# A change to a kernel

A Trainium2 kernel in raw Bass. Each change is traced through the code before it is run; then its result is given, and at the end why.

## The inputs

From the reference program:

~~~python
kernel_name = 'mk_adaln_d2_jaxref_r8_f3e6c4'
~~~

The reference program's inputs, by name, type and shape:

~~~text
L0_attn_x: float32 [1, 2048, 256]
L0_attn_Wq: float32 [256, 256]
L0_attn_Wk: float32 [256, 16]
L0_attn_Wv: float32 [256, 16]
L0_attn_Wo: float32 [256, 256]
L0_attn_bo: float32 [256]
L0_ffn_gate_weight: float32 [8, 256]
L0_ffn_wi: float32 [8, 256, 1024]
L0_ffn_wo: float32 [8, 1024, 256]
L0_c: float32 [1, 256]
L0_wmod: float32 [256, 1536]
L1_attn_W_in: float32 [256, 768]
L1_attn_b_in: float32 [768]
L1_attn_W_out: float32 [256, 256]
L1_attn_b_out: float32 [256]
L1_attn_gamma: float32 [256]
L1_attn_beta: float32 [256]
L1_ffn_gate_w: float32 [8, 256]
L1_ffn_w1: float32 [8, 512, 256]
L1_ffn_w2: float32 [8, 256, 512]
L1_ffn_w3: float32 [8, 512, 256]
L1_c: float32 [1, 256]
L1_wmod: float32 [256, 1536]
~~~

## The kernel

This version passes the check below. Parts that the changes do not touch are left out, as marked.

~~~python
import concourse.bass as bass
from concourse import mybir
from contextlib import ExitStack
FP = mybir.dt.float32
BF = mybir.dt.bfloat16
U32 = mybir.dt.uint32
ALU = mybir.AluOpType
ACT = mybir.ActivationFunctionType
AX = mybir.AxisListType
P = 128
T = 2048
D = 256
NT = T // P
KH = D // P
H, HD = 16, 16
GH = 4
NG = H // GH
QC = 512
NC = T // QC
# ... lines 20 to 40 left out
def stepper(eng, sem, count):
    def step(ins):
        count[0] += 1
        ins.then_inc(sem, 1)
        eng.wait_ge(sem, count[0])
# ... lines 46 to 51 left out
        last = nc.vector.bn_stats(k.stats[:, i, :], k.x[:, i, :])
    step(last)
    for i in tiles:
        last = nc.vector.bn_aggr(k.mv[:, i, :], k.stats[:, i, :])
    step(last)
    nc.vector.tensor_scalar_add(k.var[:, TQ * q:TQ * (q + 1)], k.mv[:, TQ * q:TQ * (q + 1), 1],
                                EPS).then_inc(var_ready, 1)
def ln_tile_stats(nc, dve, step, k, i, var_ready):
    q = i // TQ
    last = nc.vector.bn_stats(k.stats[:, i, :], k.x[:, i, :])
    if i % TQ == TQ - 1:
        step(last)
        for n in range(TQ * q, TQ * (q + 1)):
            last = nc.vector.bn_aggr(k.mv[:, n, :], k.stats[:, n, :])
        step(last)
        nc.vector.tensor_scalar_add(k.var[:, TQ * q:TQ * (q + 1)], k.mv[:, TQ * q:TQ * (q + 1), 1],
                                    EPS).then_inc(var_ready, 1)
def ln_rstd(nc, pool, k, q, var_ready, rstd_ready):
    pool.wait_ge(var_ready, q + 1)
    s = slice(TQ * q, TQ * (q + 1))
    nc.gpsimd.tensor_tensor(k.rstd[:, s], k.var[:, s], k.mhalf[:, s], ALU.pow).then_inc(rstd_ready, 1)
def ln_apply(nc, dve, step, k, q, scale, shift, rstd_ready, h_ready):
    if rstd_ready is not None:
        dve.wait_ge(rstd_ready, q + 1)
    for i in range(TQ * q, TQ * (q + 1)):
        last = nc.vector.tensor_scalar(k.h[:, i, :], k.x[:, i, :], k.mv[:, i, 0:1], k.rstd[:, i:i + 1],
                                       ALU.subtract, ALU.mult)
    step(last)
    hq = quarter(k.h, q)
    step(nc.vector.tensor_tensor(hq, hq, bcast(scale, TQ), ALU.mult))
    nc.vector.tensor_tensor(hq, hq, bcast(shift, TQ), ALU.add).then_inc(h_ready, 1)
def ln_bias(nc, dve, k, q, rstd_ready, bias_ready):
    if rstd_ready is not None:
        dve.wait_ge(rstd_ready, q + 1)
    s = slice(TQ * q, TQ * (q + 1))
    nc.vector.scalar_tensor_tensor(k.nbias[:, s], k.mv[:, s, 0], -1.0, k.rstd[:, s],
                                   ALU.mult, ALU.mult).then_inc(bias_ready, 1)
def ln_normal(nc, act, k, q, bias_ready, norm_ready):
    act.wait_ge(bias_ready, q + 1)
    for i in range(TQ * q, TQ * (q + 1)):
        last = nc.scalar.activation(k.h[:, i, :], k.x[:, i, :], ACT.Identity, bias=k.nbias[:, i:i + 1],
                                    scale=k.rstd[:, i:i + 1])
    last.then_inc(norm_ready, 1)
def normal_rows(nc, k, q, h_ready):
    for i in range(TQ * q, TQ * (q + 1)):
        last = nc.vector.tensor_scalar(k.h[:, i, :], k.x[:, i, :], k.mv[:, i, 0:1], k.rstd[:, i:i + 1],
                                       ALU.subtract, ALU.mult)
    last.then_inc(h_ready, 1)
def turned_modulated(nc, k, layer, half, out, src):
    return nc.scalar.activation(out, src, ACT.Identity, bias=k.modcol[:, layer, 0, half:half + 1],
                                scale=k.modcol[:, layer, 1, half:half + 1])
def turn_columns(nc, k, layer, bank):
    for n, row in enumerate((SB, CB)):
        for half in range(KH):
            at = P * (KH * n + half)
            last = nc.tensor.transpose(bank[:, at:at + P], k.mod[:, layer, row, P * half:P * (half + 1)], k.ident[:, :])
    return last
def column_of(bank):
    return bank.rearrange("p (n c) -> p n c", c=P)[:, :, 0]
def ln_modulate(nc, dve, step, k, q, scale, shift, norm_ready, h_ready):
    dve.wait_ge(norm_ready, q + 1)
    hq = quarter(k.h, q)
    step(nc.vector.tensor_tensor(hq, hq, bcast(scale, TQ), ALU.mult))
    nc.vector.tensor_tensor(hq, hq, bcast(shift, TQ), ALU.add).then_inc(h_ready, 1)
def transpose_quarter(nc, k, src, q, banks):
    out = []
    for half in range(KH):
        for i in range(TQ):
            last = nc.tensor.transpose(banks[half][:, P * i:P * (i + 1)],
                                       src[:, TQ * q + i, P * half:P * (half + 1)], k.ident[:, :])
        out.append(last)
    return out
# ... lines 124 to 129 stand in the diff
RING = 3
# ... lines 131 to 138 stand in the diff
    chunks, pairs = [], []
    for s, (c, g) in enumerate(groups):
        rows = [(hs, qt) for hs in range(GH) for qt in range(TQ * c, TQ * (c + 1))]
        for n, (hs, qt) in enumerate(rows):
            if c >= PAIRED and n % 2 == 0:
                pairs.append([(s,) + row for row in rows[n:n + 2]])
            for ck in range(c >= PAIRED, c + 1):
                chunks.append((s, hs, qt, ck, (len(pairs) - 1, n % 2) if c >= PAIRED and ck == 1 else None))
    start = [min(u for u, (t, kt) in enumerate(units) if t == s) for s in range(len(groups))]
    upto = [sum(ch[0] <= s for ch in chunks) for s in range(len(groups))]
    NU = len(units)
    due = [(-1, PRE)] + [(start[s] - 1 - MARGIN, upto[s]) for s in range(len(groups)) if upto[s] > PRE]
    due.append((NU - 1, len(chunks)))
    issued = [0] * NU
    for (u0, n0), (u1, n1) in zip(due, due[1:]):
        for u in range(u0 + 1, u1 + 1):
            issued[u] = n0 + (n1 - n0) * (u - u0) // (u1 - u0)
    for u in range(NU - 2, -1, -1):
        issued[u] = max(issued[u], issued[u + 1] - 5)
    ready = [PRE] + issued
    order = (("A", 0), ("A", 1), ("B", 0), ("A", 2), ("B", 1), ("C", 0), ("A", 3), ("B", 2), ("C", 1), ("B", 3),
             ("C", 2), ("C", 3))
    extras = {u: [] for u in range(NU + 1)}
    for s, (c, g) in enumerate(groups):
        if (c, g) == [t for t in groups if t[0] == c][-1]:
            first = min(start[s] + TQ * (c + 1) + 2, NU - len(order) + 1) if c else NU
            for n, (kind, t) in enumerate(order):
                extras[min(first + n, NU)].append((kind, TQ * c + t))
# ... lines 167 to 176 stand in the diff
        extras[1 + n].append(("M", m))
    first_use = {}
    for n, ch in enumerate(chunks):
        if ch[4]:
            first_use.setdefault(ch[4][0], min(u for u in range(NU) if issued[u] > n))
    per_unit, halves, k = [], [], 0
    for u in range(NU + 1):
        mine = [("P", n) for n in range(ready[u], ready[u + 1])] if u < NU else []
        first = len(entries)
        entries += mine + extras[u]
        copies = []
        while k < len(pairs) and first_use[k] <= u + 1:
            copies.append(k)
            k += 1
        if u < NU:
            halves += [("E", u, 0), ("E", u, 1)] + [("K", m) for m in copies]
        per_unit.append((list(range(first, first + len(mine))), list(range(first + len(mine), len(entries))), copies))
    assert k == len(pairs)
    return groups, units, chunks, pairs, halves, start, upto, entries, len(pre), per_unit
def pieces_before(c):
    return 7 * min(c, BY_DVE) + 9 * max(0, c - BY_DVE)
def phase_front(nc, k, a, sem, sb):
    groups, units, chunks, pairs, halves, start, upto, entries, NPRE, per_unit = front_schedule()
    at = {e: r for r, e in enumerate(entries)}
    place = {e: h for h, e in enumerate(halves)}
    last_of = {c: max(s for s, (cc, g) in enumerate(groups) if cc == c) for c in range(NC)}
    NU, NS = len(units), len(groups)
    diags = {u: n for n, u in enumerate(u for u, (s, kt) in enumerate(units) if kt >= TQ * groups[s][0])}
    last_unit = {start[s + 1] - 1 if s + 1 < NS else NU - 1: s for s in range(NS)}
    NROWDMA = 4
    ctx = ExitStack()
    with ctx:
        sc = [ctx.enter_context(nc.psum_tensor(f"f_s{s}", [P, 2, QC], FP)) for s in range(2)]
        ring = [ctx.enter_context(nc.psum_tensor(f"f_r{s}", [P, QC], FP)) for s in range(RING)]
        ot = ctx.enter_context(nc.psum_tensor("f_o", [P, QC], FP))
        pj = [sc[1][:, 0, :], sc[1][:, 1, :], ot[:, :]]
        wq, wo = sb("wq", [P, KH, D]), sb("wo", [P, KH, D])
        wqd = sb("wq_by_d", [P, KH, D])
        wk1, wk, wv = sb("wk1", [P, KH, HD]), sb("wk_rep", [P, KH, P]), sb("wv", [P, KH, HD])
        bo, kpart = sb("bo", [P, D]), sb("kpart", [P, 4])
        c_col, silu_c = sb("c_col", [P, 2, KH]), sb("silu_c", [P, KH, P])
        wmod = sb("wmod", [P, KH, MODS * D])
        modcol = sb("modcol", [P, 2, KH])
        rest = sb("rest", [P, 3, QC])
        gate_mag, gate_sgn = sb("gate_mag", [P, D]), sb("gate_sgn", [P, D])
        xh = k.h[:, 0:2 * TQ, :].rearrange("p (s i) d -> p s i d", s=2)
        hT = k.h[:, 2 * TQ:4 * TQ, :].rearrange("p i d -> p (i d)").rearrange("p (s t n) -> p s t n", s=2, t=KH)
        room = sb("room", [P, 3 * KH * QC])
        parts = room[:, :].bitcast(BF).rearrange("p (c s t n) -> p c s t n", c=2, s=3, t=KH)
        ks, vaug = sb("ks", [P, T], BF), sb("vaug", [P, NT, 32])
        qs = sb("qs", [P, NC, H, QC], BF)
        minus = sb("minus", [P, 3, P], BF)
        prob = sb("prob", [P, 2, GH, QC])
        mpart = sb("mpart", [P, 2, GH, TQ, NC])
        mneg, m2, m2t = sb("mneg", [P, GH, TQ]), sb("m2", [P, 2, GH, TQ], BF), sb("m2t", [P, NS, 32], BF)
        causal, unread = sb("causal", [P, QC]), sb("unread", [P, RING, QC], BF)
        kept = k.h[:, :, :].rearrange("p i d -> p (i d)").rearrange("p (s g n) -> p s g n", s=2, g=NG)
        own = sb("oT", [P, 2, NG, QC])
        oT = [own[:, 0], own[:, 1], kept[:, 0], kept[:, 1]]
        spare = wmod[:, :, :].rearrange("p t n -> p (t n)")
        inv = sb("inv_sum", [P, 2, H])
        on = spare[:, 0:2 * D].rearrange("p (s d) -> p s d", s=2)
        onT = spare[:, 2 * D:4 * D].rearrange("p (s t n) -> p s t n", s=2, t=KH)
        x_in = [sem(f"f_x_in{c}") for c in range(NC)]
        c_in, wmod_in = sem("f_c_in"), [sem(f"f_wmod_in{n}") for n in range(2)]
        wq_in, const_in, wo_in = sem("f_wq_in"), sem("f_const_in"), sem("f_wo_in")
        half_set, ident_set, minus_set, causal_set = sem("f_half_set"), sem("f_ident_set"), sem("f_minus_set"), sem("f_causal_set")
        pool_step = sem("f_pool_step")
        wqd_ready = sem("f_wqd_ready")
        rest_done, low_done = sem("f_rest_done"), sem("f_low_done")
        silu_done, col_done, col_ready, wk_ready = sem("f_silu_done"), sem("f_col_done"), sem("f_col_ready"), sem("f_wk_ready")
        var1_ready, rstd1_ready, xh_ready = sem("f_var1_ready"), sem("f_rstd1_ready"), sem("f_xh_ready")
        tp_done, hT_ready, pj_done, part_done = sem("f_tp_done"), sem("f_hT_ready"), sem("f_pj_done"), sem("f_part_done")
        spilled = [sem(f"f_spilled{n}") for n in range(3)]
        q_in = [sem(f"f_q_in{c}") for c in range(NC)]
        q_rest = [sem(f"f_q_rest{c}") for c in range(NC)]
        ring_done, ring_used = sem("f_ring_done"), [sem(f"f_ring_used{b}") for b in range(RING)]
        gates_ready, wo_ready, bias_added = sem("f_gates_ready"), sem("f_wo_ready"), sem("f_bias_added")
        s_done, e_done, masked = sem("f_s_done"), sem("f_e_done"), sem("f_masked")
        pv_done, o_copied = sem("f_pv_done"), sem("f_o_copied")
        rows_ready, rows_in = sem("f_rows_ready"), [sem(f"f_rows_in{s}") for s in range(NS)]
        var2_ready, rstd2_ready = sem("f_var2_ready"), sem("f_rstd2_ready")
        block = ctx.enter_context(nc.Block())
        def bank(r):
            return ring[r % RING]
        def uses(r):
            return r // RING + 1
        @block.tensor
        def _(pe):
            def free(r):
                if r >= RING:
                    pe.wait_ge(ring_used[r % RING], uses(r) - 1)
            def turn(c):
                pe.wait_ge(xh_ready, c + 1)
                if c:
                    pe.wait_ge(hT_ready, 2 * c)
                for half in range(KH):
                    for i in range(TQ):
                        last = nc.tensor.transpose(sc[0][:, half, P * i:P * (i + 1)],
                                                   xh[:, c % 2, i, P * half:P * (half + 1)], k.ident[:, :])
                    last.then_inc(tp_done, 1)
            def project(c, j):
                pe.wait_ge(hT_ready, 2 * c + 2)
                if 0 < c <= BY_DVE:
                    pe.wait_ge(rest_done, 4 * (c - 1) + j + 1)
                elif c:
                    pe.wait_ge(part_done, pieces_before(c - 1) + 6 + j + 1)
                for t in range(KH):
                    w = wk[:, t, :] if j == 2 else wqd[:, t, P * j:P * (j + 1)]
                    last = nc.tensor.matmul(pj[j], w, hT[:, c % 2, t, :], start=(t == 0), stop=(t == KH - 1))
                last.then_inc(pj_done, 1)
            def take_away(c, step, j):
                pe.wait_ge(part_done, pieces_before(c) + 3 * step + j + 1)
                piece = ks[:, QC * c:QC * (c + 1)] if j == 2 else parts[:, c % 2, step, j, :]
                nc.tensor.matmul(pj[j], minus[:, 1 + step if j == 2 else 0, :], piece, start=False, stop=True,
                                 skip_group_check=True).then_inc(pj_done, 1)
            def vals(r, c):
                free(r)
                pe.wait_ge(hT_ready, 2 * c + 2)
                for i in range(TQ):
                    for t in range(KH):
                        last = nc.tensor.matmul(bank(r)[:, HD * i:HD * (i + 1)], hT[:, c % 2, t, P * i:P * (i + 1)],
                                                wv[:, t, :], start=(t == 0), stop=(t == KH - 1))
                last.then_inc(ring_done, 1)
            def mod_rows(r, n):
                free(r)
                pe.wait_ge(wmod_in[1], 16)
                for t in range(KH):
                    last = nc.tensor.matmul(bank(r)[:, 0:D], silu_c[:, t, :], wmod[:, t, D * n:D * (n + 1)],
                                            start=(t == 0), stop=(t == KH - 1))
                last.then_inc(ring_done, 1)
# ... lines 308 to 314 stand in the diff
                    q0 = P * (qt % TQ) + 32 * j
                    last = nc.tensor.matmul(dst[32 * j:32 * (j + 1), :], qs[0:KROWS, c, GH * g + hs, q0:q0 + 32],
                                            ks[0:KROWS, QC * ck:QC * ck + w], start=True, stop=True,
                                            tile_position=(0, 32 * j))
                return last
            def turn_free(h):
                if h >= 2:
                    pe.wait_ge(e_done, h - 1)
            def first_pass(r, n):
                s, hs, qt, ck, mate = chunks[n]
                c, g = groups[s]
                diag = ck == c
                w = (qt % TQ + 1) * P if diag else QC
                free(r)
                if n == 0 or chunks[n - 1][0] != s:
                    queries(s)
                maxima_product(bank(r)[:, 0:w], s, hs, qt, ck, w).then_inc(ring_done, 1)
            def out_turn(r, i):
                free(r)
                pe.wait_ge(o_copied, last_of[i // TQ] + 1)
                for g in range(NG):
                    last = nc.tensor.transpose(bank(r)[:, P * g:P * (g + 1)], oT[i // TQ][:, g, P * (i % TQ):P * (i % TQ + 1)], k.ident[:, :])
                last.then_inc(ring_done, 1)
            def norm_turn(r, i):
                free(r)
                ra = at[("A", i)]
                pe.wait_ge(ring_used[ra % RING], uses(ra))
                for t in range(KH):
                    last = nc.tensor.transpose(bank(r)[:, P * t:P * (t + 1)], on[:, i % 2, P * t:P * (t + 1)], k.ident[:, :])
                last.then_inc(ring_done, 1)
            def out_project(r, i):
                free(r)
                rb = at[("B", i)]
                pe.wait_ge(ring_used[rb % RING], uses(rb))
                pe.wait_ge(wo_ready, 2)
                for t in range(KH):
                    last = nc.tensor.matmul(bank(r)[:, 0:D], onT[:, i % 2, t, :], wo[:, t, :],
                                            start=(t == 0), stop=(t == KH - 1))
                last.then_inc(ring_done, 1)
            def entry(r):
                kind, n = entries[r]
                {"V": vals, "M": mod_rows, "P": first_pass, "A": out_turn, "B": norm_turn, "C": out_project}[kind](r, n)
            def scores(u, pair):
                s, kt = units[u]
                c, g = groups[s]
                off = max(0, kt - TQ * c) * P
                h = place[("E", u, pair)]
                turn_free(h)
                for i in range(2):
                    for j in range(4):
                        k0 = P * kt + 32 * j
                        last = nc.tensor.matmul(sc[h % 2][32 * j:32 * (j + 1), i, off:QC], ks[0:KALL, k0:k0 + 32],
                                                qs[0:KALL, c, GH * g + 2 * pair + i, off:QC],
                                                start=True, stop=True, tile_position=(0, 32 * j))
                last.then_inc(s_done, 1)
            def values(u):
                s, kt = units[u]
                c, g = groups[s]
                off = max(0, kt - TQ * c) * P
                if u in diags:
                    pe.wait_ge(masked, 2 * diags[u] + 2)
                else:
                    pe.wait_ge(e_done, place[("E", u, 1)] + 1)
                if kt == 0 and s:
                    pe.wait_ge(o_copied, s)
                for j in range(GH):
                    last = nc.tensor.matmul(ot[32 * j:32 * (j + 1), off:QC], vaug[:, kt, :],
                                            prob[:, u % 2, j, off:QC], start=(kt == 0), stop=(kt == TQ * (c + 1) - 1),
                                            tile_position=(0, 32 * j))
                last.then_inc(pv_done, 1)
            pe.wait_ge(silu_done, 1)
            pe.wait_ge(wmod_in[0], 16)
            for m in range(2):
                for half in range(KH):
                    for t in range(KH):
                        last = nc.tensor.matmul(ot[:, 2 * m + half:2 * m + half + 1],
                                                wmod[:, t, D * m + P * half:D * m + P * (half + 1)],
                                                silu_c[:, t, 0:1], start=(t == 0), stop=(t == KH - 1))
            last.then_inc(col_done, 1)
            pe.wait_ge(ident_set, 1)
            turn(0)
            pe.wait_ge(wq_in, 16 * 3)
            pe.wait_ge(wk_ready, 1)
            pe.wait_ge(wqd_ready, KH)
            pe.wait_ge(col_ready, 2)
            pe.wait_ge(minus_set, 3)
            nxt = 0
            def early(count):
                nonlocal nxt
                for r in range(nxt, nxt + count):
# ... lines 405 to 411 stand in the diff
                if c + 1 < NC:
                    turn(c + 1)
                if c >= BY_DVE:
                    for step in range(2):
# ... lines 416 to 424 stand in the diff
                if kt == 0:
                    pe.wait_ge(rows_in[s], 16 * NROWDMA)
                scores(u, 0)
                for r in mine[0:1]:
                    entry(r)
                scores(u, 1)
                for r in mine[1:3]:
                    entry(r)
                if u:
                    values(u - 1)
                for r in mine[3:] + more:
                    entry(r)
            values(NU - 1)
            for r in per_unit[NU][1]:
                entry(r)
        @block.scalar
        def _(act):
            xv = a.L0_attn_x[0, :, :].rearrange("(i p) d -> p i d", p=P)
            act.dma_start(quarter(k.x, 0), xv[:, 0:TQ, :]).then_inc(x_in[0], 16)
            act.wait_ge(c_in, 16 * 2)
            for layer, dst in enumerate((silu_c[:, :, :], k.mod[:, 1, GB, :].rearrange("p (t n) -> p t n", t=KH))):
                nc.scalar.activation(dst, last_bcast(c_col[:, layer, :], P), ACT.Silu).then_inc(silu_done, 1)
            def copy_turned(c):
                if c >= 2:
                    act.wait_ge(ring_done, at[("V", c - 2)] + 1)
                for half in range(KH):
                    act.wait_ge(tp_done, 2 * c + half + 1)
                    nc.scalar.activation(hT[:, c % 2, half, :], sc[0][:, half, :], ACT.Identity,
                                         bias=modcol[:, 0, half:half + 1], scale=modcol[:, 1, half:half + 1]).then_inc(hT_ready, 1)
            def piece(c, step, j):
                act.wait_ge(pj_done, 3 * min(c, BY_DVE) + 9 * max(0, c - BY_DVE) + 3 * step + j + 1)
                if j == 2:
                    nc.scalar.activation(ks[:, QC * c:QC * (c + 1)], pj[2], ACT.Identity, bias=kpart[:, 3:4],
                                         scale=kpart[:, 0:1]).then_inc(part_done, 1)
                else:
                    if c >= 2:
                        act.wait_ge(spilled[step], 16 * (c - 1))
                    nc.scalar.copy(parts[:, c % 2, step, j, :], pj[j]).then_inc(part_done, 1)
            def copy_mod(r, n):
                act.wait_ge(ring_done, r + 1)
                nc.scalar.copy(k.mod[:, 0, n, :], bank(r)[:, 0:D]).then_inc(ring_used[r % RING], 1)
            def copy_norm(r, i):
                act.wait_ge(ring_done, r + 1)
                nc.scalar.copy(onT[:, i % 2, :, :].rearrange("p t n -> p (t n)"),
                               bank(r)[:, 0:D]).then_inc(ring_used[r % RING], 1)
            def entry(r):
                kind, n = entries[r]
                if kind == "M":
                    copy_mod(r, n)
                if kind == "B":
                    copy_norm(r, n)
            def copy_out(s):
                c, g = groups[s]
                u = max(v for v in last_unit if last_unit[v] == s)
                act.wait_ge(pv_done, u + 1)
                nc.scalar.copy(oT[c][:, g, :], ot[:, :]).then_inc(o_copied, 1)
            act.wait_ge(wq_in, 16 * 3)
            for t in range(KH):
                nc.scalar.copy(wqd[:, t, :].rearrange("p (d h) -> p d h", d=HD),
                               wq[:, t, :].rearrange("p (h d) -> p d h", d=HD)).then_inc(wqd_ready, 1)
            act.wait_ge(col_ready, 2)
            act.wait_ge(const_in, 16 * 2)
            copy_turned(0)
            for c in range(NC):
                for j in range(3):
                    piece(c, 0, j)
                if c + 1 < NC:
                    copy_turned(c + 1)
                if c < BY_DVE:
                    for j in range(2):
                        act.wait_ge(rest_done, 4 * c + j + 1)
                        nc.scalar.copy(parts[:, c % 2, 1, j, :], rest[:, j, :]).then_inc(part_done, 1)
# ... lines 497 to 504 left out
            for r in range(NPRE):
                entry(r)
            for u, (s, kt) in enumerate(units):
# ... lines 508 to 518 left out
                for r in per_unit[u][0] + per_unit[u][1]:
                    entry(r)
            copy_out(NS - 1)
            for r in per_unit[NU][1]:
                entry(r)
        @block.vector
        def _(dve):
# ... lines 526 to 542 left out
            def have(m):
                r = at[("M", m)]
# ... lines 545 to 586 left out
            def entry(r):
                kind, n = entries[r]
                if kind == "V" and n >= BY_DVE:
                    copy_v(r, n)
                if kind == "P":
                    maxima(r, n)
                if kind == "A":
                    normalise(r, n)
                if kind == "C":
                    add_out(r, n)
# ... lines 597 to 602 left out
                nc.vector.scalar_tensor_tensor(rest[:, 2, :], kc, kpart[:, 1:2], pj[2], ALU.mult, ALU.add).then_inc(rest_done, 1)
                for j in range(2):
                    dve.wait_ge(part_done, pieces_before(c) + 3 + j + 1)
                    nc.vector.tensor_tensor(parts[:, c % 2, 2, j, :], rest[:, j, :], parts[:, c % 2, 1, j, :],
                                            ALU.subtract).then_inc(low_done, 1)
                dve.wait_ge(part_done, pieces_before(c) + 6)
                nc.vector.scalar_tensor_tensor(rest[:, 2, :], kc, kpart[:, 2:3], rest[:, 2, :], ALU.mult, ALU.add).then_inc(rest_done, 1)
            stats(0)
            dve.wait_ge(wq_in, 16 * 3)
            nc.vector.tensor_copy(wk[:, :, :].rearrange("p t (r d) -> p t r d", r=P // HD),
                                  wk1[:, :, :].unsqueeze(2).to_broadcast([P, KH, P // HD, HD])).then_inc(wk_ready, 1)
            normal(0)
            dve.wait_ge(col_done, 1)
            nc.vector.tensor_copy(modcol[:, 0, :], ot[:, 0:KH]).then_inc(col_ready, 1)
            nc.vector.tensor_scalar_add(modcol[:, 1, :], ot[:, KH:2 * KH], 1.0).then_inc(col_ready, 1)
            stats(1)
            normal(1)
            for c in range(BY_DVE):
                stats(c + 2)
                split(c)
                copy_v(at[("V", c)], c)
                normal(c + 2)
            dve.wait_ge(causal_set, 2)
            for r in range(NPRE):
                entry(r)
            for u in range(NU):
                if u == GATE_AT:
                    gate_row(GA)
                    dve.sem_inc(gates_ready, 1)
                if u == NU - 6:
                    scale_row(CB)
                    gate_row(GB)
                for r in per_unit[u][0] + per_unit[u][1]:
                    entry(r)
            for r in per_unit[NU][1]:
                entry(r)
            dve.wait_ge(rstd2_ready, NC)
        @block.sync
        def _(sp):
            for layer, col in enumerate((a.L0_c, a.L1_c)):
                sp.dma_start(c_col[:, layer, :], col.rearrange("a (t p) -> p (a t)", p=P),
                             allow_slow_non_contiguous=True).then_inc(c_in, 16)
            wm = a.L0_wmod.rearrange("(t p) n -> p t n", p=P)
            xv = a.L0_attn_x[0, :, :].rearrange("(i p) d -> p i d", p=P)
            sp.dma_start(wmod[:, :, 0:2 * D], wm[:, :, 0:2 * D]).then_inc(wmod_in[0], 16)
            for w, dst in ((a.L0_attn_Wq, wq), (a.L0_attn_Wk, wk1), (a.L0_attn_Wv, wv)):
                sp.dma_start(dst[:, :, :], w.rearrange("(t p) n -> p t n", p=P)).then_inc(wq_in, 16)
            sp.dma_start(kpart[:, :], a.kpart).then_inc(const_in, 16)
            sp.dma_start(bo[:, :], a.L0_attn_bo.partition_broadcast(P)).then_inc(const_in, 16)
            for c in range(1, NC):
                sp.dma_start(quarter(k.x, c), xv[:, TQ * c:TQ * (c + 1), :]).then_inc(x_in[c], 16)
            sp.dma_start(wmod[:, :, 2 * D:MODS * D], wm[:, :, 2 * D:MODS * D]).then_inc(wmod_in[1], 16)
            sp.dma_start(wo[:, :, :], a.L0_attn_Wo.rearrange("(t p) n -> p t n", p=P)).then_inc(wo_in, 16)
            def spill(c):
                for part in range(3):
                    if c < BY_DVE and part == 2:
                        sp.wait_ge(low_done, 2 * (c + 1))
                    else:
                        sp.wait_ge(part_done, pieces_before(c) + 3 * part + 2)
                    sp.dma_start(k.q_dram[c, part, :, :].rearrange("(t p) n -> p t n", p=P),
                                 parts[:, c % 2, part, :, :]).then_inc(spilled[part], 16)
            def load_queries(c, h0, h1, landed):
                for part in range(3):
                    sp.wait_ge(spilled[part], 16 * (c + 1))
                src = k.q_dram[c, :, :, :].rearrange("s (d h) n -> (s d) (h n)", d=HD)[:, QC * h0:QC * h1]
                dst = qs[:, c, :, :].rearrange("r h n -> r (h n)")[:, QC * h0:QC * h1]
                for row, count in ((0, 3 * HD), (3 * HD, 3 * HD), (6 * HD, HD)):
                    sp.dma_start(dst[row:row + count, :], src[0:count, :]).then_inc(landed, 16)
            def rows(s):
                c, g = groups[s]
                sp.wait_ge(rows_ready, s + 1)
                for b in range(4):
# ... lines 675 to 689 stand in the diff
                    for t in range(KH):
                        sp.dma_start(k.g_in[:, layer, t, :], w[:, P * t:P * (t + 1)].rearrange("e p -> p e")).then_inc(k.gate_in, 16)
        @block.gpsimd
        def _(pool):
            step = stepper(pool, pool_step, [0])
            nc.gpsimd.memset(k.mhalf[:, :], -0.5).then_inc(half_set, 1)
            step(nc.gpsimd.memset(k.ident[:, :], 0.0))
            nc.gpsimd.affine_select(out=k.ident[:, :], in_=k.ident[:, :], compare_op=ALU.not_equal, fill=1.0,
                                    base=0, pattern=[[-1, P]], channel_multiplier=1).then_inc(ident_set, 1)
            pool.wait_ge(half_set, 1)
            ln_rstd(nc, pool, k, 0, var1_ready, rstd1_ready)
            pool.wait_ge(ident_set, 1)
            pool.wait_ge(const_in, 16 * 2)
            nc.gpsimd.tensor_scalar(minus[:, 0, :], k.ident[:, :], -1.0, None, ALU.mult).then_inc(minus_set, 1)
            for n in range(1, 3):
                nc.gpsimd.tensor_scalar(minus[:, n, :], k.ident[:, :], kpart[:, n:n + 1], None, ALU.mult).then_inc(minus_set, 1)
            for c in range(1, NC):
                ln_rstd(nc, pool, k, c, var1_ready, rstd1_ready)
            step(nc.gpsimd.memset(vaug[:, :, HD:32], 0.0))
            nc.gpsimd.memset(vaug[:, :, HD:HD + 1], 1.0)
            nc.gpsimd.memset(k.ones_bf[:, :], 1.0).then_inc(pool_step, 1)
            nc.gpsimd.memset(causal[:, :], 0.0).then_inc(causal_set, 1)
            pool.wait_ge(causal_set, 1)
            nc.gpsimd.affine_select(out=causal[:, QC - P:QC], in_=causal[:, QC - P:QC], compare_op=ALU.is_ge, fill=NEG,
                                    base=0, pattern=[[-1, P]], channel_multiplier=1).then_inc(causal_set, 1)
            pool.wait_ge(pool_step, 3)
            nc.gpsimd.affine_select(out=k.before[:, :], in_=k.ones_bf[:, :], compare_op=ALU.is_gt, fill=0.0,
                                    base=0, pattern=[[1, P]], channel_multiplier=-1)
            done = sem("f_bias_step")
            def fold_gate():
                pool.wait_ge(gates_ready, 1)
                pool.wait_ge(wo_in, 16)
                pool.wait_ge(xh_ready, NC)
                for t in range(KH):
                    nc.gpsimd.tensor_tensor(wo[:, t, :], wo[:, t, :], k.mod[:, 0, GA, :], ALU.mult).then_inc(wo_ready, 1)
                nc.gpsimd.tensor_tensor(bo[:, :], bo[:, :], k.mod[:, 0, GA, :], ALU.mult).then_inc(done, 1)
                pool.wait_ge(done, 1)
            def add_bias(c):
                nc.gpsimd.tensor_tensor(quarter(k.x, c), quarter(k.x, c), bcast(bo[:, :], TQ), ALU.add).then_inc(bias_added, 1)
            done_order = sorted(range(NC), key=lambda c: at[("C", TQ * c + TQ - 1)])
            unit_of = {r: v for v in range(NU) for r in per_unit[v][1]}
            rstd_after = {unit_of[at[("C", TQ * c + TQ - 1)]] + 1: n for n, c in enumerate(done_order) if at[("C", TQ * c + TQ - 1)] in unit_of}
            def rstd2(n):
                c = done_order[n]
                pool.wait_ge(var2_ready, n + 1)
                s_ = slice(TQ * c, TQ * (c + 1))
                nc.gpsimd.tensor_tensor(k.rstd[:, s_], k.var[:, s_], k.mhalf[:, s_], ALU.pow).then_inc(rstd2_ready, 1)
            for u, (s, kt) in enumerate(units):
                if u == 12:
                    fold_gate()
                if u in range(13, 17):
                    add_bias(u - 13)
                if u in rstd_after:
                    rstd2(rstd_after[u])
                if u in diags:
                    off = (kt - TQ * groups[s][0]) * P
                    for pair in range(2):
                        pool.wait_ge(e_done, place[("E", u, pair)] + 1)
                        block_ = prob[:, u % 2, 2 * pair:2 * pair + 2, off:off + P]
                        nc.gpsimd.affine_select(out=block_, in_=block_, compare_op=ALU.is_ge, fill=0.0, base=0,
                                                pattern=[[0, 2], [1, P]], channel_multiplier=-1).then_inc(masked, 1)
            for n in range(len(rstd_after), NC):
                rstd2(n)
            pool.wait_ge(rstd2_ready, NC)
def load_weights0(sp, k, a, e, s):
    sp.dma_start(k.wi[:, s, :, :], a.L0_ffn_wi[e, :, :].rearrange("(t p) n -> p t n", p=P)).then_inc(k.w_in0[s], 16)
    sp.dma_start(k.wo_e[:, s, :, :], a.L0_ffn_wo[e, :, :].rearrange("(t p) n -> p t n", p=P)).then_inc(k.w_in0[s], 16)
MIX_LOADS = 8
HALVES = 6 * E
TURNED = [0, 1, 2, 3, 5, 4, 6, 7]
def raw_of(k, e):
    if e in (4, 7):
        return k.rot_t[:, :, :, :].rearrange("p i s n -> p (i s n)")[:, 0:3072]
    slot = {0: 4, 1: 5, 2: 6, 3: 7, 5: 4, 6: 7}[e]
    return k.flat1[:, 3072 * slot:3072 * (slot + 1)]
def load_raw(sp, k, a, e):
    raw = raw_of(k, e)
    for m, w in enumerate((a.L1_ffn_w1, a.L1_ffn_w3)):
# ... lines 768 to 771 left out
def half_of(k, n):
    at = 6 * TURNED[n // 6] + n % 6
    return k.flat1[:, 512 * at:512 * (at + 1)]
# ... lines 775 to 803 left out
def gather_rows0(nc, k, e):
    s = e % 2
    for r, (r0, rn) in enumerate(SLOT_TILES):
# ... lines 807 to 810 left out
def phase_first_experts(nc, k, a, sem):
    NST = len(SLOT_TILES)
    NI, RT = F0 // P, SLOT_TILES
    ctx = ExitStack()
    with ctx:
# ... lines 816 to 846 left out
        slot, taken, row = sb("slot", [P, E, NST]), sb("taken", [P, E, NST]), sb("row", [P, E, NST])
# ... lines 848 to 862 left out
        wi, wo, rows = k.wi, k.wo_e, k.rows0
# ... lines 864 to 906 left out
        def _(pe):
# ... lines 908 to 965 left out
            def transposes(i, s):
# ... lines 967 to 970 left out
                for t in range(KH):
                    for r, (r0, rn) in enumerate(RT):
                        last = nc.tensor.transpose(pt[t][:, r0:r0 + rn], rows[0:rn, s, r, P * t:P * (t + 1)],
                                                   k.ident[0:rn, 0:rn])
                last.then_inc(t_done, 1)
            def expert(i, s, more):
# ... lines 977 to 989 left out
                for r, (r0, rn) in enumerate(RT):
# ... lines 991 to 1053 left out
        def _(dve):
# ... lines 1055 to 1137 left out
            step(stt(slot[:, :, :], inv[:, 1, :, :], float(P), inv[:, 0, :, :], ALU.mult, ALU.add))
            step(ts(row[:, :, :], slot[:, :, :], -1.0, 0.0, ALU.add, ALU.max))
            nc.vector.tensor_copy(k.tok0[:, :], row[:, :, :].rearrange("p e r -> p (e r)")).then_inc(tok_ready, 1)
            step(ts(taken[:, :, :], slot[:, :, :], 0.5, None, ALU.is_gt))
# ... lines 1142 to 1172 left out
            for e in range(E):
# ... lines 1174 to 1178 left out
                for r, (r0, rn) in enumerate(RT):
# ... lines 1180 to 1188 left out
        def _(pool):
# ... lines 1190 to 1204 left out
            for e in range(E):
# ... lines 1206 to 1211 left out
                for r, (r0, rn) in enumerate(RT):
# ... lines 1213 to 1220 left out
def phase_router1(nc, k, a, sem):
    ctx = ExitStack()
    with ctx:
# ... lines 1224 to 1243 left out
        pick, slot = sb("pick", [P, 2, NT, E]), sb("slot", [P, 2 * NT])
# ... lines 1245 to 1259 left out
        def _(sp):
            rows = k.h_rows.rearrange("(i p) d -> p i d", p=P)
            q = NC - 1
            sp.wait_ge(h_ready, 1)
            sp.dma_start(rows[:, TQ * q:TQ * (q + 1), :], quarter(k.h, q)).then_inc(k.kept_h1, 16)
# ... lines 1265 to 1351 left out
        def _(dve):
# ... lines 1353 to 1415 left out
            step(nc.vector.reduce_sum(slot[:, :], pick[:, :, :, :].rearrange("p j i e -> p (j i) e"), AX.X))
            step(nc.vector.tensor_copy(slot_i[:, :], slot[:, :]))
            step(ts(slot_i[:, :], slot_i[:, :], 7, None, ALU.arith_shift_right))
            step(nc.vector.tensor_copy(blk_of[:, :], slot_i[:, :]))
            step(stt(pos[:, :], blk_of[:, :], -float(BLK), slot[:, :], ALU.mult, ALU.add))
# ... lines 1421 to 1457 left out
def phase_mix(nc, k, a, sem):
    ctx = ExitStack()
    with ctx:
# ... lines 1461 to 1523 left out
        def _(sp):
# ... lines 1525 to 1533 left out
            rows = k.h_rows.rearrange("(i p) d -> p i d", p=P)
            kept = k.sum1[0:T, :].rearrange("(i p) d -> p i d", p=P)
            for q in range(NC - 1):
                sp.wait_ge(normal3_ready, q + 1)
                sp.dma_start(rows[:, TQ * q:TQ * (q + 1), :], quarter(k.h, q)).then_inc(k.kept_h1, 16)
# ... lines 1539 to 1752 left out
        def _(act):
# ... lines 1754 to 1762 left out
            def squares(i):
                def square(n, src, slot):
                    if n >= 4:
                        act.wait_ge(norm_ready, n - 3)
                    nc.scalar.activation(sq[:, n % 4, :], src, ACT.Square,
                                         accum_out=norm2[:, i, slot:slot + 1]).then_inc(norm_ready, 1)
# ... lines 1769 to 1895 left out
def phase_experts1(nc, k, a, sem, out):
    FT = F1 // P
    ctx = ExitStack()
    with ctx:
# ... lines 1900 to 1902 left out
        py = [ctx.enter_context(nc.psum_tensor(f"e1_y{s}", [P, D], FP)) for s in range(2)]
# ... lines 1904 to 2000 left out
        def _(act):
            def rows(i, s):
                b = 2 * i + s
                act.wait_ge(t_done, b + 1)
                turned_modulated(nc, k, 1, 0, xT[:, s, 0, :], px[:, 0, :])
                turned_modulated(nc, k, 1, 1, xT[:, s, 1, :], px[:, 1, :]).then_inc(xT_ready, 1)
# ... lines 2007 to 2015 left out
            def body(i, s, peeled, more=True, tail=False):
                silu(i, s, peeled)
                if not tail:
                    rows(i + s, 1 - s)
                if more:
                    gate_weights(i + 1, s)
            rows(0, 0)
# ... lines 2023 to 2155 left out
def build(nc, a, out, upto=99):
    ctx = ExitStack()
    with ctx:
        def sem(name):
            return ctx.enter_context(nc.semaphore(name))
        early = []
        def early_sem(name):
            early.append(nc.alloc_semaphore(name=name))
            return early[-1]
# ... lines 2165 to 2168 left out
        k.h_rows = nc.dram_tensor("h_rows", [T, D], FP).ap()
# ... lines 2170 to 2187 left out
        k.before = sbuf(ctx, "before", [P, P], BF)
# ... lines 2189 to 2193 left out
        nc.clear_and_free_semaphores(early)
# ... lines 2195 to 2246 left out
def consts():
# ... lines 2248 to 2250 left out
    for g, part in enumerate((0, 0, 0, 1, 1, 1, 2)):
# ... lines 2252 to 2282 left out
~~~

## The check

Each version is built for the chip and then run in the instruction-level simulator with its race detector on. The run must end, and the outputs must be finite and agree with the reference within bounds. A version can fail by a data race, a semaphore race, a deadlock, NaN or inf, wrong values, a read of memory that it has not written, or a refusal by the build. The simulator fills memory that was never written with NaN and refuses most reads of bytes that still belong to an earlier tile.

## Change 1, to the kernel above

~~~diff
--- before.py
+++ after.py
@@ -124,6 +124,7 @@
 PRE = 43
 BY_DVE = 2
 EARLY = {2: (2,) * 8 + (0,), 3: (3,) * 9}
+V_LAST = (3, 3)
 MARGIN = 4
 GATE_AT = 8
 MOD_ORDER = [GA, SB, CB, GB]
@@ -131,8 +132,8 @@
 QLOADS = 3
 COPIES = 3
 PAIRED = NC
-ORDER = ([(c, 0) for c in range(NC)] + [(NC - 1, g) for g in range(1, NG)]
-         + [(c, g) for c in range(NC - 2, -1, -1) for g in range(1, NG)])
+CHUNKS = (0, 0, 1, 1, 0, 2, 2, 3, 3, 3, 3, 2, 2, 1, 1, 0)
+ORDER = [(c, CHUNKS[:s].count(c)) for s, c in enumerate(CHUNKS)]
 def front_schedule():
     groups = list(ORDER)
     units = [(s, kt) for s, (c, g) in enumerate(groups) for kt in range(TQ * (c + 1))]
@@ -167,10 +168,13 @@
     entries = []
     pre, n = [], 0
     for c in range(NC):
-        for count in EARLY.get(c, ()):
+        for slot, count in enumerate(EARLY.get(c, ())):
             pre += [("P", n + j) for j in range(count)]
             n += count
-        pre.append(("V", c))
+            if (c, slot) == V_LAST:
+                pre.append(("V", c))
+        if c != V_LAST[0]:
+            pre.append(("V", c))
     assert n == PRE
     entries += pre
     for n, m in enumerate(MOD_ORDER):
@@ -308,7 +312,7 @@
             def queries(s):
                 c, g = groups[s]
                 pe.wait_ge(part_done, pieces_before(c + 1))
-                pe.wait_ge(q_rest[c] if g else q_in[c], 16 * QLOADS)
+                pe.wait_ge(q_rest[c] if g >= 2 else q_in[c], 16 * QLOADS)
             def maxima_product(dst, s, hs, qt, ck, w):
                 c, g = groups[s]
                 for j in range(4):
@@ -405,7 +409,7 @@
                     entry(r)
                 nxt += count
             for c in range(NC):
-                between = EARLY.get(c, (0,) * 9)
+                between = [count + ((c, slot) == V_LAST) for slot, count in enumerate(EARLY.get(c, (0,) * 9))]
                 for j in range(3):
                     project(c, j)
                     early(between[j])
@@ -416,9 +420,8 @@
                         for j in range(3):
                             take_away(c, step, j)
                             early(between[3 + 3 * step + j])
-                early(1)
-            for r in range(at[("V", NC - 1)] + 1, NPRE):
-                entry(r)
+                if c != V_LAST[0]:
+                    early(1)
             pe.wait_ge(part_done, pieces_before(NC))
             for u, (s, kt) in enumerate(units):
                 mine, more, copies = per_unit[u]
@@ -675,15 +678,16 @@
                     dst = qs[BROW:BROW + 2, c, GH * g:GH * (g + 1), :].rearrange("o h (t b r) -> o (h t) b r", b=4, r=32)[:, :, b, :]
                     sp.dma_start(dst, m2t[32 * b:32 * (b + 1), s, :]).then_inc(rows_in[s], 16)
             spill(0)
-            load_queries(0, 0, GH, q_in[0])
+            load_queries(0, 0, 2 * GH, q_in[0])
             for c in range(1, NC):
                 spill(c)
-                load_queries(c, 0, GH, q_in[c])
+                load_queries(c, 0, 2 * GH, q_in[c])
                 if c >= 2:
                     rows(c - 2)
-            for c in range(NC - 1, -1, -1):
-                load_queries(c, GH, H, q_rest[c])
-            for s in range(2, NS):
+            for s, c in enumerate((0, NC - 1, NC - 2, NC - 3)):
+                load_queries(c, 2 * GH, H, q_rest[c])
+                rows(s + 2)
+            for s in range(6, NS):
                 rows(s)
             with nc.allow_non_contiguous_dma(reason="4096 numbers, off the critical path"):
                 for layer, w in enumerate((a.L0_ffn_gate_weight, a.L1_ffn_gate_w)):
~~~

### Trace

1. The diff, hunk by hunk.
 - Constants: adds `V_LAST = (3, 3)`.
 - `ORDER`: rebuilt from `CHUNKS`, sixteen (c, g) groups. It feeds units, chunks, `start`, `last_of`, `diags` and the extras.
 - `pre` list: ("V", 3) moves from the end to after slot 3 of c = 3.
 - `queries`: `g >= 2` now selects `q_rest`.
 - `between` and the `early` calls: slot 3 of c = 3 gains one entry; the trailing `early(1)` goes for c = 3, and so does the catch-up loop.
 - SP: the first load takes heads 0-7, the second 8-15; the `q_rest` order becomes 0, 3, 2, 1, with `rows(2..5)` between.

2. Groups by hand. `CHUNKS` gives s0 (0,0), s1 (0,1), s2 (1,0), s3 (1,1), s4 (0,2), s5 (2,0), s6 (2,1), s7-s10 (3,0..3), s11 (2,2), s12 (2,3), s13 (1,2), s14 (1,3), s15 (0,3). Each c appears four times, so all sixteen groups exist once. Units number 4·(4+8+12+16) = 160, so NU = 160. The late starts are s10 = 100, s11 = 116, s12 = 128, s13 = 140, s14 = 148, s15 = 156.

3. Does `pre` agree with what the tensor engine issues? `pre` is V0, V1, 16 P, V2, then for c = 3: 12 P, V3, 15 P. That is 43 P, meeting `assert n == PRE`, and NPRE = 47. On the engine, c = 0 and 1 issue one entry each, c = 2 issues 8·2 + 0 + 1 = 17, and c = 3 issues 3,3,3,4,3,3,3,3,3 = 28. The sum is 47. `between[3 + 3*step + j]` at step 0, j 0 is the slot holding four, so V3 comes fourth there, as in `pre`. With the catch-up loop gone nothing is issued twice or dropped.

4. Can V3 run that early? `vals` waits `hT_ready` at 8, already demanded by `project(3, j)`. `copy_turned` waits on V0 and V1 only, whose places do not move. oT[3] overlays the hT half of `k.h`, but its first `copy_out` waits for a `pv_done` from group s7, far behind V3 on the tensor engine. No clash here.

5. Early P entries. During c = 2, chunks 0-15 belong to s0 and need `q_in[0]` at 48. During c = 3, chunks 16-31 belong to (0,1): g = 1 selects `q_in[0]`, whose loads now cover heads 0-7, and (0,1) uses heads 4-7. Chunks 32-42 belong to (1,0) and need `q_in[1]`. SP issues both after `spill(0)` and `spill(1)`, behind no wait on later work. Three DMAs raise each semaphore to 48, the full count, so a passed wait means the bytes have landed, as the Trainium skill's DMA page states.

6. Could SP block itself? Its tail is rest(0), rows 2, rest(3), rows 3, rest(2), rows 4, rest(1), rows 5, then rows 6 to 15. Groups 2 and 3 need only `q_in[1]`; group 4 = (0,2) needs `q_rest[0]`, issued before `rows(2)`. Group 9 needs `q_rest[3]`, group 11 `q_rest[2]`, group 13 `q_rest[1]`, all issued before `rows(5)`. The SP order holds.

7. Do the P entries still get ahead of their groups? For s2, `upto` = 64 and start = 8, so 64 are due at unit 3; the backward pass then sets issued to 49, 54, 59, 64 for units 0 to 3. Unit 0 issues six, which `mine[0:1]`, `mine[1:3]` and `mine[3:]` cover. `due` stays ascending because the starts ascend.

8. The extras also depend on `ORDER`. The lines are `first = min(start[s] + TQ * (c + 1) + 2, NU - len(order) + 1) if c else NU` and `extras[min(first + n, NU)]`. `order` has 12 items, so the cap is 149.
 - c = 3, s10: min(100 + 18, 149) = 118. The group's last unit is 115, whose `values` are issued in unit 116. Safe.
 - c = 2, s12: min(128 + 14, 149) = 142. Its last unit is 139, whose `values` are issued in unit 140. Safe.
 - c = 1, s14: min(148 + 10, 149) = 149. The cap binds, and the group's own units run from 148 to 155.
 - c = 0, s15: everything goes at NU = 160, after `values(159)`.

9. Is unit 149 too early for ("A", 4)? `out_turn(r, 4)` issues `pe.wait_ge(o_copied, last_of[i // TQ] + 1)`. Here i // TQ = 1 and `last_of[1]` = 14, so the wait is for 15. `o_copied` rises only in `copy_out`, once per group. A fifteenth rise includes s14 or s15. `copy_out(14)` waits `pv_done` at u + 1, where u is the last unit of s14, start[15] - 1 = 155, so 156. `copy_out(15)` waits for 160.

10. Where is the tensor engine then? In unit 149 it issues scores, then `values(148)`, then `mine[3:] + more`, in which `more` is `extras[149]` and holds ("A", 4). By then 149 `values` have been issued, so `pv_done` can reach at most 149. `values(149)` through `values(155)` sit behind the blocked wait in the same instruction stream. The copy on ScalarE needs 156 and the tensor engine waits for that copy. Neither can move.

11. Could the old order have met the same cap harmlessly? There (1,3) was s12, starting at 140 and ending at 151, with three c = 0 groups filling units 148 to 159 only if its start were so placed; the exact sum is 160 - 12 - 8 = 140, last unit 147. Its `values(147)` came in unit 148, so the wait at 149 could be met. (The end "151" above is wrong; 147 is right.) The new order leaves only four units after s14, so the cap reaches inside the group.

12. Could omitted ScalarE lines rescue it? They can only decide when `copy_out` is called; its `pv_done` wait is inside the printed body, and a semaphore wait at 156 cannot pass at 149. Nothing printed raises `pv_done` outside `values`.

13. Weighing. The V move, the query loads and the SP order close. The capped extras create a cycle between the tensor engine and ScalarE at unit 149, on every schedule, before the phase can produce an output. The forecast is a deadlock.

Verdict before the run: it deadlocks (chance of passing: 3 in 100).

### Result

The version deadlocked.

~~~text
DeadlockException: Deadlock detected!
simulate(): machine quiescent with 60 timeline(s) still parked — deadlock:
  core 0 I-10294: parked on SemWait { wait: SyncWait { sync_type: semaphore, id: 154, ant_name: Some("f_rows_ready"), wait_mode: sem_ge_imm, wait_value: Some(16), wait_reg: None }, receive_overhead_ns: 0 }
  core 0 I-10573: parked on SemWait { wait: SyncWait { sync_type: semaphore, id: 150, ant_name: Some("f_e_done"), wait_mode: sem_ge_imm, wait_value: Some(305), wait_reg: None }, receive_overhead_ns: 35 }
[cut]
~~~

## Trying a fix

Steps 8 to 10 found it: `out_turn` at unit 149 waits for group 14's copy. `f_e_done` at 305 fits Pool's mask of unit 152; `f_rows_ready` at 16 is `rows(15)`. Other waits are cut. The repair must delay chunk 1's extras until unit 158; uncapping `first` does.

~~~diff
--- before.py
+++ after.py
@@ -163,5 +163,5 @@
     for s, (c, g) in enumerate(groups):
         if (c, g) == [t for t in groups if t[0] == c][-1]:
-            first = min(start[s] + TQ * (c + 1) + 2, NU - len(order) + 1) if c else NU
+            first = start[s] + TQ * (c + 1) + 2 if c else NU
             for n, (kind, t) in enumerate(order):
                 extras[min(first + n, NU)].append((kind, TQ * c + t))
~~~

Chunk 1's extras now begin at unit 158, after `values(155)` in unit 156; those past the end gather at `NU`, ahead of chunk 0's. They also no longer interleave with chunk 2's extras at 142 to 153, which share the two slots of `on` and `onT`. Chunks 3 and 2 keep their places. `rstd2(2)` and `rstd2(3)` fall to Pool's closing loop. The remaining risk is a left-out ScalarE or VectorE line that depends on the new group order. Chance of passing: 87 in 100.

The patched version passed the check.

The run confirms that moving chunk 1's extras breaks the cycle with the new order kept; the patched version was not run on a chip. "must delay chunk 1's extras until unit 158" is too strict: `values(155)` is issued before `more` in unit 156, so the `pv_done` count that the copy needs is then on its way. From unit 157 on the wait adds nothing new, since `values(156)`, issued there before `more`, already waits for the same `o_copied` count. Whether 156 itself would do rests on where the left-out ScalarE lines call `copy_out(14)`. The patch cures the fault and gives up overlap: ten of the twelve extras now follow the last unit.

## Why change 1 failed

The rule comes from the code: a wait must not depend, directly or through other engines, on a later instruction of its own queue. Before the change the same cap was harmless, because (1,3) was group 12, units 140 to 147, and `values(147)` was issued in unit 148, ahead of the extras. A chip would hang too; the Trainium skill's page on debugging hangs lists unsatisfiable semaphore waits as a cause (not run).

The trace in hindsight. The forecast was right, and by the real cause. Steps 8 to 10 decided it. Recounted: 160 units, 43 early P and 47 early entries, issue targets 49, 54, 59, 64, and last-group starts 100, 128, 148 and 156 all hold. Step 11 has false words, "ending at 151"; the start at 140 is right, the last unit is 147, and the step corrects it itself.

Step 12 concerned omitted ScalarE lines that call `copy_out`; the printed wait inside it suffices. The trace did not note that the capped extras of c = 1, from 149, also overlapped those of c = 2, at 142 to 153, on the two slots of `on` and `onT`; the patch removes that overlap too, and no run tested it alone. The patched version keeps the moved V entry, the query loads and the SP order, so its run supports steps 4 to 7.

To carry over. When the order of work groups changes, recompute every schedule position derived from it, those clamped to the end of the list included, and check that whatever a wait needs from its own queue, directly or through other engines, is issued on that queue before the wait.
